# A change to a kernel

A Trainium2 kernel in raw Bass. Each change is traced through the code before it is run; then its result is given, and at the end why.

## The inputs

From the reference program:

~~~python
kernel_name = 'mk_dlrm_tower_d1_rec_r8_55f27a'
~~~

The reference program's inputs, by name, type and shape:

~~~text
r_dense_proj: float32 [2048, 128]
ids: int32 [2048, 26]
tbl_0: float32 [1000, 128]
tbl_1: float32 [1000, 128]
tbl_2: float32 [12500, 128]
tbl_3: float32 [1000, 128]
tbl_4: float32 [1250, 128]
tbl_5: float32 [125000, 128]
tbl_6: float32 [1250, 128]
tbl_7: float32 [12500, 128]
tbl_8: float32 [1000, 128]
tbl_9: float32 [1250, 128]
tbl_10: float32 [12500, 128]
tbl_11: float32 [1000, 128]
tbl_12: float32 [12500, 128]
tbl_13: float32 [1000, 128]
tbl_14: float32 [1250, 128]
tbl_15: float32 [1000, 128]
tbl_16: float32 [1250, 128]
tbl_17: float32 [12500, 128]
tbl_18: float32 [1000, 128]
tbl_19: float32 [12500, 128]
tbl_20: float32 [1000, 128]
tbl_21: float32 [1250, 128]
tbl_22: float32 [12500, 128]
tbl_23: float32 [1250, 128]
tbl_24: float32 [1000, 128]
tbl_25: float32 [1000, 128]
W_top1: float32 [607, 512]
b_top1: float32 [512]
W_top2: float32 [512, 256]
b_top2: float32 [256]
W_top3: float32 [256, 1]
~~~

## The kernel

This version passes the check below.

~~~python
from contextlib import ExitStack
import numpy as np
import concourse.bass as bass
from concourse import mybir
F32 = mybir.dt.float32
F32R = mybir.dt.float32r
I32 = mybir.dt.int32
ACT = mybir.ActivationFunctionType
ALU = mybir.AluOpType
P = 128
D = 128
TABLES = 26
VECS = TABLES + 1
LOOKUPS = 8
LOOK_ROWS = 1000
LOOK_K = 125
LOOK_CH = LOOK_ROWS // LOOK_K
UNIT_CH = LOOK_CH // 2
SLOTS = 4
GATHERS = TABLES - LOOKUPS
ROWS = 1 + GATHERS
ROW = 28
HALF = ROW // 2
FOLD = HALF - 1
QUAD = 32
PAIRS = VECS * (VECS - 1) // 2
CHUNKS = 3
CHUNK = PAIRS // CHUNKS
GROUP = 4
GROUPS = -(-ROWS // GROUP)
DVE_GROUPS = (2,)
ACT_GROUPS = (0, 1, 3, 4)
PARTS = LOOKUPS - 1
GRAM_PARTS = tuple(QUAD * n // PARTS for n in range(PARTS + 1))
H1, H2 = 512, 256
def pair_rows(fields):
    vector = [0] + [1 + f for f in fields]
    rows = []
    for i in range(FOLD):
        for p in range(VECS):
            a, b = (p, i + HALF) if p < i + HALF else (i, p - FOLD)
            a, b = sorted((vector[a], vector[b]))
            rows.append(a * VECS - a * (a + 1) // 2 + b - a - 1)
    return np.array(rows)
def build(nc, dense, ids, look_ids, tables, look_tables, w1_dense, w1_pairs, b1, w2, b2, w3,
          fold_mask, identity, row_numbers, out):
    batch = dense.shape[0]
    tiles = batch // P
    pairs = tiles // 2
    assert tiles % 2 == 0 and pairs >= 3 and len(tables) == GATHERS and GROUPS == 5
    PAIR = 2 * P
    with ExitStack() as ctx:
        def sb(name, shape, dt=F32):
            return ctx.enter_context(nc.sbuf_tensor(name, shape, dt))
        def psum(name, shape):
            return ctx.enter_context(nc.psum_tensor(name, shape, F32))
        def sem(name):
            return ctx.enter_context(nc.semaphore(name))
        ids_sb = [sb(f"ids{j}", [P, GATHERS], I32) for j in range(2)]
        vecs = [sb(f"vecs{j}", [P, ROWS, D]) for j in range(2)]
        vecs_T = [sb(f"vecs_T{j}", [D, P, ROW]) for j in range(2)]
        raw = [sb(f"raw{k}", [P, LOOK_CH * D]) for k in range(2)]
        look_hi = sb("look_hi", [LOOK_K, LOOKUPS, LOOK_CH, D], F32R)
        look_lo = sb("look_lo", [LOOK_K, LOOKUPS, LOOK_CH, D], F32R)
        assert LOOKUPS % 2 == 0 and LOOKUPS % SLOTS == 0
        STEP_IDS = LOOKUPS // 2
        step_ids = [sb(f"step_ids{a}", [P, STEP_IDS, PAIR], I32) for a in range(2)]
        onehot = sb("onehot", [LOOK_K, SLOTS, UNIT_CH, PAIR], F32R)
        looked = sb("looked", [D, LOOKUPS, PAIR])
        row_no = sb("row_no", [P, LOOK_CH])
        gram_rows = sb("gram_rows", [P, 2, FOLD, QUAD])
        pair_rows_sb = sb("pair_rows_sb", [P, PAIRS])
        dense_hi, dense_lo = sb("dense_hi", [D, PAIR], F32R), sb("dense_lo", [D, PAIR], F32R)
        pairs_hi, pairs_lo = sb("pairs_hi", [P, CHUNKS, PAIR], F32R), sb("pairs_lo", [P, CHUNKS, PAIR], F32R)
        h1_hi, h1_lo = sb("h1_hi", [P, H1 // P, PAIR], F32R), sb("h1_lo", [P, H1 // P, PAIR], F32R)
        h2_T = sb("h2_T", [P, H2 // P, PAIR])
        y_row = sb("y_row", [1, PAIR])
        w1_hi, w1_lo = sb("w1_hi", [P, 1 + CHUNKS, H1], F32R), sb("w1_lo", [P, 1 + CHUNKS, H1], F32R)
        w2_hi, w2_lo = sb("w2_hi", [P, H1 // P, H2], F32R), sb("w2_lo", [P, H1 // P, H2], F32R)
        b2_sb = sb("b2_sb", [P, H2 // P])
        w3_sb = sb("w3_sb", [P, H2 // P])
        ident = sb("ident", [P, P])
        mask = sb("mask", [P, FOLD, FOLD], I32)
        vec_dve = psum("vec_dve", [P, GROUP, P])
        vec_act = [psum(f"vec_act{j}", [P, GROUP, P]) for j in range(2)]
        gram = psum("gram", [P, QUAD, QUAD])
        small = psum("small", [P, 512])
        hid1 = psum("hid1", [P, 2, PAIR])
        hid1_end = gram[:, 0:QUAD // 2, :].rearrange("p g n -> p (g n)").rearrange("p (c b) -> p c b", c=2)
        look_ps = psum("look_ps", [D, 512])[:, 0:PAIR]
        pairs_ps = small[:, 0:CHUNKS * P].rearrange("p (c b) -> p c b", c=CHUNKS)
        hid2 = small[:, :].rearrange("p (c b) -> p c b", c=H2 // P)
        y_ps = small[0:1, 0:PAIR]
        ids_in = [sem(f"ids_in{j}") for j in range(2)]
        dense_in = [sem(f"dense_in{j}") for j in range(2)]
        gathered = [sem(f"gathered{j}") for j in range(2)]
        step_ids_in = [sem(f"step_ids_in{a}") for a in range(2)]
        raw_in = [sem(f"raw_in{k}") for k in range(2)]
        raw_high, raw_split = sem("raw_high"), sem("raw_split")
        onehot_made, onehot_used, looked_up, merged = sem("onehot_made"), sem("onehot_used"), sem("looked_up"), sem("merged")
        gather_begun, fold_begun = sem("gather_begun"), sem("fold_begun")
        ident_in, weights_in, mask_in, row_no_in = sem("ident_in"), sem("weights_in"), sem("mask_in"), sem("row_no_in")
        dve_set, w1d_summed = sem("dve_set"), sem("w1d_summed")
        turned_dve, turned_act = sem("turned_dve"), sem("turned_act")
        copied_dve, copied_act = sem("copied_dve"), sem("copied_act")
        dense_high, dense_split = sem("dense_high"), sem("dense_split")
        gram_ready, gram_turned = sem("gram_ready"), sem("gram_turned")
        half_copied, folded = sem("half_copied"), sem("folded")
        pairs_ready, pairs_high, pairs_split = sem("pairs_ready"), sem("pairs_high"), sem("pairs_split")
        h1_ready, h1_high, h1_split = sem("h1_ready"), sem("h1_high"), sem("h1_split")
        h2_ready, h2_copied = sem("h2_ready"), sem("h2_copied")
        y_ready, y_copied, y_out = sem("y_ready"), sem("y_copied"), sem("y_out")
        def at(n):
            return bass.ds(n * P, P)
        def two_parts(tile, k):
            return tile[0:k, :].rearrange("p (c n) -> p c n", c=2)
        def item_count(n):
            return 16 * (n // 2 + 1 + (n >= W1_PAIRS2 and n % 2 == W1_PAIRS2 % 2))
        def positive(n):
            return not isinstance(n, int) or n > 0
        W1_DENSE, W1_PAIRS01, W1_PAIRS2, W2 = range(LOOKUPS, LOOKUPS + 4)
        ITEMS = LOOKUPS + 4
        FIRST_TURN = 4
        def units(a):
            return [(i, (a * LOOKUPS + i) // 2, (a * LOOKUPS + i) % 2) for i in range(LOOKUPS)]
        with nc.Block() as block:
            @block.sync
            def _(sp):
                def load(t, j):
                    if positive(t - 1):
                        sp.wait_ge(turned_act, len(ACT_GROUPS) * (t - 1))
                    sp.dma_start(ids_sb[j][:, :], ids[at(t), :]).then_inc(ids_in[j], 16)
                    sp.dma_start(vecs[j][:, 0, :], dense[at(t), :]).then_inc(dense_in[j], 16)
                def load_step(s, a, pair):
                    if positive(s - 1):
                        sp.wait_ge(onehot_made, LOOKUPS * (s - 1))
                    first = a * LOOKUPS // 2
                    src = look_ids[first:first + STEP_IDS, bass.ds(pair * PAIR, PAIR)]
                    sp.dma_start(step_ids[a][:, :, :],
                                 src.unsqueeze(0).broadcast_to([P, STEP_IDS, PAIR])).then_inc(step_ids_in[a], 16)
                def load_raw(n):
                    if n >= 2:
                        sp.wait_ge(raw_split, n - 1)
                    if n < LOOKUPS:
                        dst, src = raw[n % 2][0:LOOK_K, :], look_tables[n].rearrange("(p c) d -> p (c d)", c=LOOK_CH)
                    elif n == W1_DENSE:
                        dst, src = two_parts(raw[n % 2], D), w1_dense.rearrange("(c k) n -> k c n", k=D)
                    elif n == W1_PAIRS01:
                        dst, src = two_parts(raw[n % 2], CHUNK), w1_pairs[0:2 * CHUNK, :].rearrange("(c k) n -> k c n", k=CHUNK)
                    elif n == W1_PAIRS2:
                        dst, src = raw[n % 2][0:CHUNK, 0:H1], w1_pairs[2 * CHUNK:3 * CHUNK, :]
                    else:
                        dst = raw[n % 2][:, :].rearrange("p (c n) -> p c n", c=H1 // P)
                        src = w2.rearrange("(c k) n -> k c n", k=P)
                    sp.dma_start(dst, src).then_inc(raw_in[n % 2], 16)
                load(0, 0)
                load_raw(0)
                sp.dma_start(row_no[:, :], row_numbers).then_inc(row_no_in, 16)
                load_step(0, 0, 0)
                load_raw(1)
                load_step(1, 1, 0)
                load(1, 1)
                sp.dma_start(ident[:, :], identity).then_inc(ident_in, 16)
                for n in range(2, LOOKUPS):
                    load_raw(n)
                load_step(2, 0, 1)
                sp.dma_start(mask[:, :, :].rearrange("p i q -> p (i q)"), fold_mask).then_inc(mask_in, 16)
                sp.dma_start(b2_sb[:, :], b2).then_inc(weights_in, 16)
                sp.dma_start(w3_sb[:, :], w3).then_inc(weights_in, 16)
                load_raw(W1_DENSE)
                load_raw(W1_PAIRS01)
                load_step(3, 1, 1)
                load(2, 0)
                load_raw(W1_PAIRS2)
                sp.dma_start(raw[W1_PAIRS2 % 2][CHUNK:CHUNK + 1, 0:H1], b1).then_inc(raw_in[W1_PAIRS2 % 2], 16)
                load(3, 1)
                load_raw(W2)
                with sp.Fori(2, pairs) as r:
                    load_step(2 * r, 0, r)
                    load_step(2 * r + 1, 1, r)
                    load(2 * r, 0)
                    load(2 * r + 1, 1)
                sp.wait_ge(y_out, 16 * pairs)
            @block.gpsimd
            def _(pool):
                def gather(t, j, n):
                    if positive(t - 1):
                        pool.wait_ge(turned_act, len(ACT_GROUPS) * (t - 1))
                    pool.wait_ge(ids_in[j], 16 * n)
                    pool.sem_inc(gather_begun, 1)
                    for k in range(GATHERS):
                        nc.gpsimd.indirect_dma_start(
                            out=vecs[j][:, 1 + k, :], out_offset=None, in_=tables[k],
                            in_offset=bass.IndirectOffsetOnAxis(ap=ids_sb[j][:, k:k + 1], axis=0),
                        ).then_inc(gathered[j], 16)
                gather(0, 0, 1)
                gather(1, 1, 1)
                with pool.Fori(1, pairs) as r:
                    gather(2 * r, 0, r + 1)
                    gather(2 * r + 1, 1, r + 1)
            @block.tensor
            def _(pe):
                def turn_group(t, j, q):
                    if q in DVE_GROUPS:
                        n = len(DVE_GROUPS) * t + DVE_GROUPS.index(q)
                        bank, ready, copied, free = vec_dve, turned_dve, copied_dve, n
                    else:
                        k = ACT_GROUPS.index(q)
                        n = len(ACT_GROUPS) * t + k
                        bank, ready, copied, free = vec_act[k % 2], turned_act, copied_act, n - 1
                    if positive(free):
                        pe.wait_ge(copied, free)
                    for v in range(q * GROUP, min(ROWS, (q + 1) * GROUP)):
                        last = nc.tensor.transpose(bank[:, v - q * GROUP, :], vecs[j][:, v, :], ident[:, :])
                    last.then_inc(ready, 1)
                def look_up(s, a, pair, i):
                    _, f, half = units(a)[i]
                    if isinstance(pair, int) and pair == 0 and half == 0:
                        pe.wait_ge(raw_split, f + 1)
                    pe.wait_ge(onehot_made, LOOKUPS * s + i + 1)
                    if half == 0 and positive(LOOKUPS * pair + f):
                        pe.wait_ge(looked_up, LOOKUPS * pair + f)
                    for c in range(UNIT_CH):
                        ch = half * UNIT_CH + c
                        nc.tensor.matmul(look_ps, look_hi[:, f, ch, :], onehot[:, i % SLOTS, c, :],
                                         start=ch == 0, stop=False)
                        last = nc.tensor.matmul(look_ps, look_lo[:, f, ch, :], onehot[:, i % SLOTS, c, :],
                                                start=False, stop=ch == LOOK_CH - 1)
                    last.then_inc(onehot_used, 1)
                def pairs_out(t, after=None):
                    pe.wait_ge(folded, t + 1)
                    if positive(t):
                        pe.wait_ge(pairs_split, t)
                    if after is not None:
                        pe.wait_ge(y_copied, after)
                    for c in range(CHUNKS):
                        last = nc.tensor.transpose(
                            pairs_ps[0:CHUNK, c, :],
                            pair_rows_sb[:, c * CHUNK:(c + 1) * CHUNK], ident[:, :])
                    last.then_inc(pairs_ready, 1)
                def split_product(psum_out, operands):
                    for n, (w_hi, w_lo, x_hi, x_lo, k, k_lo) in enumerate(operands):
                        nc.tensor.matmul(psum_out, w_lo[0:k], x_hi[0:k], start=n == 0, stop=False)
                        nc.tensor.matmul(psum_out, w_hi[0:k_lo], x_lo[0:k_lo], start=False, stop=False)
                        last = nc.tensor.matmul(psum_out, w_hi[0:k], x_hi[0:k],
                                                start=False, stop=n == len(operands) - 1)
                    return last
                def layer1(m, half, psum_out=hid1):
                    if half == 0:
                        pe.wait_ge(pairs_split, 2 * m + 2)
                        pe.wait_ge(dense_split, 2 * m + 2)
                    if psum_out is hid1 and positive(2 * m + half):
                        pe.wait_ge(h1_split, 2 * m + half)
                    for o in range(2):
                        cols = slice((2 * half + o) * P, (2 * half + o + 1) * P)
                        operands = [(w1_hi[:, 0, cols], w1_lo[:, 0, cols], dense_hi[:, :], dense_lo[:, :], D, D)]
                        for c in range(CHUNKS):
                            k = CHUNK + (c == CHUNKS - 1)
                            operands.append((w1_hi[:, 1 + c, cols], w1_lo[:, 1 + c, cols],
                                             pairs_hi[:, c, :], pairs_lo[:, c, :], k, CHUNK))
                        last = split_product(psum_out[:, o, :], operands)
                    last.then_inc(h1_ready, 1)
                def layer2(m, t):
                    pe.wait_ge(h1_split, 2 * m + 2)
                    pe.wait_ge(pairs_split, t)
                    for o in range(H2 // P):
                        cols = slice(o * P, (o + 1) * P)
                        last = split_product(hid2[:, o, :], [
                            (w2_hi[:, c, cols], w2_lo[:, c, cols], h1_hi[:, c, :], h1_lo[:, c, :], P, P)
                            for c in range(H1 // P)])
                    last.then_inc(h2_ready, 1)
                def layer3(m):
                    pe.wait_ge(h2_copied, m + 1)
                    for c in range(H2 // P):
                        last = nc.tensor.matmul(y_ps, w3_sb[:, c:c + 1], h2_T[:, c, :],
                                                start=c == 0, stop=c == H2 // P - 1)
                    last.then_inc(y_ready, 1)
                def gram_part(j, part):
                    for g in range(GRAM_PARTS[part], GRAM_PARTS[part + 1]):
                        for s in range(P // QUAD):
                            v = vecs_T[j][:, s * QUAD + g, :]
                            last = nc.tensor.matmul(
                                gram[s * QUAD:s * QUAD + VECS, g, 0:2 * FOLD], v[:, 0:VECS],
                                v.rearrange("d (h n) -> d h n", h=2)[:, :, 0:FOLD], start=True, stop=True)
                    return last
                def turn_rows(t, j, pair):
                    pe.wait_ge(dense_in[j], 16 * (pair + 1))
                    pe.wait_ge(gathered[j], 16 * GATHERS * (pair + 1))
                    for q in range(GROUPS):
                        turn_group(t, j, q)
                def wait_for_vecs(t):
                    pe.wait_ge(copied_dve, len(DVE_GROUPS) * (t + 1))
                    pe.wait_ge(copied_act, len(ACT_GROUPS) * (t + 1))
                    pe.wait_ge(merged, t + 1)
                    if positive(t):
                        pe.wait_ge(gram_turned, t)
                def tile(t, j, pair, first=False, mlp=True, look=True):
                    def unit(i):
                        if look:
                            look_up(t + 2, j, pair + 1, i)
                    if not first:
                        turn_rows(t, j, pair)
                        pairs_out(t - 1, after=pair - 1 if j == 0 and positive(pair - 1) else None)
                    unit(0)
                    if mlp and j == 0:
                        layer1(pair - 1, 0)
                    if mlp and j == 1:
                        layer2(pair - 1, t)
                    unit(1)
                    wait_for_vecs(t)
                    gram_part(j, 0)
                    if mlp and j == 0:
                        layer1(pair - 1, 1)
                    if mlp and j == 1:
                        layer3(pair - 1)
                    for part in range(1, PARTS):
                        unit(part + 1)
                        last = gram_part(j, part)
                    last.then_inc(gram_ready, 1)
                pe.wait_ge(ident_in, 16)
                pe.wait_ge(dve_set, 3)
                for i in range(LOOKUPS):
                    look_up(0, 0, 0, i)
                for i in range(LOOKUPS):
                    if i == FIRST_TURN:
                        turn_rows(0, 0, 0)
                    look_up(1, 1, 0, i)
                tile(0, 0, 0, first=True, mlp=False)
                tile(1, 1, 0, mlp=False)
                pe.wait_ge(raw_split, ITEMS)
                pe.wait_ge(weights_in, 2 * 16)
                with pe.Fori(1, pairs - 1) as r:
                    tile(2 * r, 0, r)
                    tile(2 * r + 1, 1, r)
                tile(tiles - 2, 0, pairs - 1, look=False)
                last = tiles - 1
                pairs_out(last - 1)
                layer2(pairs - 2, last)
                layer3(pairs - 2)
                turn_rows(last, 1, pairs - 1)
                wait_for_vecs(last)
                for part in range(PARTS):
                    end = gram_part(1, part)
                end.then_inc(gram_ready, 1)
                pairs_out(last, after=pairs - 1)
                layer1(pairs - 1, 0)
                pe.wait_ge(gram_turned, tiles)
                layer1(pairs - 1, 1, hid1_end)
                layer2(pairs - 1, tiles)
                layer3(pairs - 1)
            def copy_group(engine_copy, bank, j, q):
                lo, hi = q * GROUP, min(ROWS, (q + 1) * GROUP)
                return engine_copy(vecs_T[j][:, :, lo:hi].rearrange("d b v -> d v b"), bank[:, 0:hi - lo, :])
            @block.vector
            def _(dve):
                def turn(t):
                    dve.wait_ge(gram_ready, t + 1)
                    nc.vector.transpose(gram_rows[:, :, :, :].rearrange("p h n m -> p (h n m)"),
                                        gram[:, :, 0:2 * FOLD].rearrange("p g n -> p n g")).then_inc(gram_turned, 1)
                    block_ip = pair_rows_sb[:, :].rearrange("p (i m) -> p i m", i=FOLD)
                    dve.wait_ge(gram_turned, t + 1)
                    if positive(t):
                        dve.wait_ge(pairs_ready, t)
                    nc.vector.tensor_copy(block_ip, gram_rows[:, 1, :, 0:VECS]).then_inc(half_copied, 1)
                    dve.wait_ge(half_copied, t + 1)
                    dve.sem_inc(fold_begun, 1)
                    nc.vector.copy_predicated(block_ip[:, :, HALF:VECS], mask[:, :, :],
                                              gram_rows[:, 0, :, 1:HALF]).then_inc(folded, 1)
                def copy(t, j, k):
                    dve.wait_ge(turned_dve, len(DVE_GROUPS) * t + k + 1)
                    copy_group(nc.vector.tensor_copy, vec_dve, j, DVE_GROUPS[k]).then_inc(copied_dve, 1)
                def make_unit(s, a, i, f, half):
                    if positive(LOOKUPS * s + i + 1 - SLOTS):
                        dve.wait_ge(onehot_used, LOOKUPS * s + i + 1 - SLOTS)
                    for c in range(UNIT_CH):
                        ch = half * UNIT_CH + c
                        last = nc.vector.tensor_scalar(
                            onehot[:, i % SLOTS, c, :], step_ids[a][0:LOOK_K, f - a * LOOKUPS // 2, :],
                            row_no[0:LOOK_K, ch:ch + 1], None, ALU.is_equal)
                    last.then_inc(onehot_made, 1)
                def take_low(n, lo, hi, source):
                    dve.wait_ge(raw_high, n + 1)
                    return nc.vector.tensor_tensor(lo, source, hi.bitcast(F32), ALU.subtract).then_inc(raw_split, 1)
                def pairs_low(t, j):
                    dve.wait_ge(pairs_high, t + 1)
                    at_t = slice(j * P, (j + 1) * P)
                    nc.vector.tensor_tensor(pairs_lo[0:CHUNK, :, at_t], pairs_ps[0:CHUNK, :, :],
                                            pairs_hi[0:CHUNK, :, at_t].bitcast(F32), ALU.subtract).then_inc(pairs_split, 1)
                def dense_low(t, j):
                    dve.wait_ge(dense_high, t + 1)
                    at_t = slice(j * P, (j + 1) * P)
                    nc.vector.tensor_tensor(dense_lo[:, at_t], vecs_T[j][:, :, 0],
                                            dense_hi[:, at_t].bitcast(F32), ALU.subtract).then_inc(dense_split, 1)
                def h1_low(m, half, psum_in=hid1):
                    dve.wait_ge(h1_high, 2 * m + half + 1)
                    outs = slice(2 * half, 2 * half + 2)
                    nc.vector.scalar_tensor_tensor(out=h1_lo[:, outs, :], in0=psum_in[:, :, :], scalar=0.0,
                                                   in1=h1_hi[:, outs, :].bitcast(F32), op0=ALU.max,
                                                   op1=ALU.subtract).then_inc(h1_split, 1)
                def tile(t, j, pair, first=False, mlp=True, look=True):
                    made = units(j)
                    def unit(i):
                        if look:
                            make_unit(t + 2, j, *made[i])
                    if look:
                        dve.wait_ge(step_ids_in[j], 16 * (pair + 2))
                    unit(0)
                    unit(1)
                    if not first:
                        turn(t - 1)
                        copy(t, j, 0)
                        pairs_low(t - 1, 1 - j)
                    unit(2)
                    if j == 1:
                        dense_low(t - 1, 0)
                        dense_low(t, 1)
                    if mlp and j == 0:
                        h1_low(pair - 1, 0)
                    unit(3)
                    unit(4)
                    if mlp and j == 0:
                        h1_low(pair - 1, 1)
                    for i in range(5, LOOKUPS):
                        unit(i)
                nc.vector.memset(gram[:, 0:16, :], 0.0).then_inc(dve_set, 1)
                nc.vector.memset(gram[:, 16:32, :], 0.0).then_inc(dve_set, 1)
                nc.vector.memset(pairs_hi[96:P, CHUNKS - 1, :].bitcast(F32), 1.0).then_inc(dve_set, 1)
                dve.wait_ge(row_no_in, 16)
                for s in range(2):
                    dve.wait_ge(step_ids_in[s], 16)
                    for i, f, half in units(s):
                        if s == 1 and i == FIRST_TURN + 2:
                            copy(0, 0, 0)
                        make_unit(s, s, i, f, half)
                        if half == 0:
                            take_low(f, look_lo[:, f, :, :].rearrange("p c d -> p (c d)"),
                                     look_hi[:, f, :, :].rearrange("p c d -> p (c d)"), raw[f % 2][0:LOOK_K, :])
                tile(0, 0, 0, first=True, mlp=False)
                dve.wait_ge(mask_in, 16)
                both = raw[W1_DENSE % 2]
                dve.wait_ge(raw_in[W1_DENSE % 2], item_count(W1_DENSE))
                nc.vector.tensor_tensor(both[:, 0:H1], both[:, 0:H1], both[:, H1:2 * H1], ALU.add).then_inc(w1d_summed, 1)
                take_low(W1_DENSE, w1_lo[:, 0, :], w1_hi[:, 0, :], both[:, 0:H1])
                take_low(W1_PAIRS01, w1_lo[0:CHUNK, 1:3, :], w1_hi[0:CHUNK, 1:3, :],
                         two_parts(raw[W1_PAIRS01 % 2], CHUNK))
                tile(1, 1, 0, mlp=False)
                take_low(W1_PAIRS2, w1_lo[0:CHUNK + 1, 3, :], w1_hi[0:CHUNK + 1, 3, :],
                         raw[W1_PAIRS2 % 2][0:CHUNK + 1, 0:H1])
                take_low(W2, w2_lo[:, :, :].rearrange("p c n -> p (c n)"),
                         w2_hi[:, :, :].rearrange("p c n -> p (c n)"), raw[W2 % 2][:, :])
                with dve.Fori(1, pairs - 1) as r:
                    tile(2 * r, 0, r)
                    tile(2 * r + 1, 1, r)
                tile(tiles - 2, 0, pairs - 1, look=False)
                last = tiles - 1
                turn(last - 1)
                pairs_low(last - 1, 0)
                copy(last, 1, 0)
                dense_low(last - 1, 0)
                dense_low(last, 1)
                turn(last)
                pairs_low(last, 1)
                h1_low(pairs - 1, 0)
                h1_low(pairs - 1, 1, hid1_end)
            @block.scalar
            def _(act):
                def copy(t, j, k):
                    bank = vec_act[k % 2]
                    act.wait_ge(turned_act, len(ACT_GROUPS) * t + k + 1)
                    if k == 0 and positive(t - 1):
                        act.wait_ge(dense_split, t - 1)
                    copy_group(nc.scalar.copy, bank, j, ACT_GROUPS[k]).then_inc(copied_act, 1)
                def dense_to_high(t, j, copied):
                    act.wait_ge(copied_act, copied)
                    nc.scalar.copy(dense_hi[:, j * P:(j + 1) * P], vecs_T[j][:, :, 0]).then_inc(dense_high, 1)
                def pairs_to_high(t, j):
                    act.wait_ge(pairs_ready, t + 1)
                    nc.scalar.copy(pairs_hi[0:CHUNK, :, j * P:(j + 1) * P], pairs_ps[0:CHUNK, :, :]
                                   ).then_inc(pairs_high, 1)
                def relu1(m, half, psum_in=hid1):
                    act.wait_ge(h1_ready, 2 * m + half + 1)
                    nc.scalar.activation(h1_hi[:, 2 * half:2 * half + 2, :], psum_in[:, :, :], ACT.Relu).then_inc(h1_high, 1)
                def relu2(m):
                    act.wait_ge(h2_ready, m + 1)
                    nc.scalar.activation(h2_T[:, 0, :], hid2[:, 0, :], ACT.Relu, bias=b2_sb[:, 0:1])
                    nc.scalar.activation(h2_T[:, 1, :], hid2[:, 1, :], ACT.Relu,
                                         bias=b2_sb[:, 1:2]).then_inc(h2_copied, 1)
                def result(m):
                    act.wait_ge(y_ready, m + 1)
                    if positive(m):
                        act.wait_ge(y_out, 16 * m)
                    nc.scalar.copy(y_row[0:1, :], y_ps).then_inc(y_copied, 1)
                    act.wait_ge(y_copied, m + 1)
                    act.dma_start(out[0:1, bass.ds(m * PAIR, PAIR)], y_row[0:1, :]).then_inc(y_out, 16)
                def take_looked(s, a, pair, i):
                    _, f, half = units(a)[i]
                    if half == 1:
                        if f == 0 and positive(pair):
                            act.wait_ge(merged, 2 * pair)
                        act.wait_ge(onehot_used, LOOKUPS * s + i + 1)
                        nc.scalar.copy(looked[:, f, :], look_ps).then_inc(looked_up, 1)
                def merge(t, j, pair):
                    act.wait_ge(looked_up, LOOKUPS * (pair + 1))
                    nc.scalar.copy(vecs_T[j][:, :, ROWS:VECS].rearrange("d b v -> d v b"),
                                   looked[:, :, j * P:(j + 1) * P]).then_inc(merged, 1)
                def copies(t, j):
                    for k in range(len(ACT_GROUPS)):
                        copy(t, j, k)
                def merge_pair(pair):
                    merge(2 * pair, 0, pair)
                    merge(2 * pair + 1, 1, pair)
                def dense_pair(pair):
                    dense_to_high(2 * pair, 0, len(ACT_GROUPS) * 2 * pair + 1)
                    dense_to_high(2 * pair + 1, 1, len(ACT_GROUPS) * (2 * pair + 1) + 1)
                def tile(t, j, pair, first=False, mlp=True, look=True):
                    def unit(i):
                        if look:
                            take_looked(t + 2, j, pair + 1, i)
                    if not first:
                        copies(t, j)
                        pairs_to_high(t - 1, 1 - j)
                    unit(0)
                    if j == 0:
                        merge_pair(pair)
                        if mlp:
                            relu1(pair - 1, 0)
                    else:
                        dense_pair(pair)
                        if mlp:
                            relu2(pair - 1)
                    unit(1)
                    if mlp and j == 0:
                        relu1(pair - 1, 1)
                    if mlp and j == 1:
                        result(pair - 1)
                    for i in range(2, LOOKUPS):
                        unit(i)
                def take_high(n, hi, source):
                    act.wait_ge(raw_in[n % 2], item_count(n))
                    nc.scalar.copy(hi, source).then_inc(raw_high, 1)
                def table_to_high(k):
                    take_high(k, look_hi[:, k, :, :].rearrange("p c d -> p (c d)"), raw[k % 2][0:LOOK_K, :])
                ahead = LOOKUPS // 2
                for k in range(ahead):
                    table_to_high(k)
                for s in range(2):
                    for i, f, half in units(s):
                        if s == 1 and i == FIRST_TURN:
                            copies(0, 0)
                        take_looked(s, s, 0, i)
                        if half == 1 and f + ahead < LOOKUPS:
                            table_to_high(f + ahead)
                tile(0, 0, 0, first=True, mlp=False)
                act.wait_ge(w1d_summed, 1)
                take_high(W1_DENSE, w1_hi[:, 0, :], raw[W1_DENSE % 2][:, 0:H1])
                take_high(W1_PAIRS01, w1_hi[0:CHUNK, 1:3, :], two_parts(raw[W1_PAIRS01 % 2], CHUNK))
                act.wait_ge(dve_set, 3)
                act.wait_ge(weights_in, 2 * 16)
                tile(1, 1, 0, mlp=False)
                take_high(W1_PAIRS2, w1_hi[0:CHUNK + 1, 3, :], raw[W1_PAIRS2 % 2][0:CHUNK + 1, 0:H1])
                take_high(W2, w2_hi[:, :, :].rearrange("p c n -> p (c n)"), raw[W2 % 2][:, :])
                with act.Fori(1, pairs - 1) as r:
                    tile(2 * r, 0, r)
                    tile(2 * r + 1, 1, r)
                tile(tiles - 2, 0, pairs - 1, look=False)
                last = tiles - 1
                pairs_to_high(last - 1, 0)
                relu2(pairs - 2)
                result(pairs - 2)
                copies(last, 1)
                dense_pair(pairs - 1)
                pairs_to_high(last, 1)
                relu1(pairs - 1, 0)
                relu1(pairs - 1, 1, hid1_end)
                relu2(pairs - 1)
                result(pairs - 1)
def kernel(**inputs):
    import concourse.bacc as bacc
    from concourse.bass_utils import run_bass_kernel_spmd
    nc = bacc.Bacc("TRN2", target_bir_lowering=False, num_devices=1)
    w1 = np.asarray(inputs["W_top1"])
    dense = np.ascontiguousarray(inputs["r_dense_proj"])
    ids = np.asarray(inputs["ids"])
    small = [f for f in range(TABLES) if inputs[f"tbl_{f}"].shape[0] == LOOK_ROWS][:LOOKUPS]
    large = [f for f in range(TABLES) if f not in small]
    arrays = {
        "dense": dense,
        "ids": np.ascontiguousarray(ids[:, large]),
        "look_ids": np.ascontiguousarray(ids[:, small].T),
        "w1_dense": np.ascontiguousarray(np.concatenate([w1[0:D], w1[D + PAIRS:]], axis=0)),
        "w1_pairs": np.ascontiguousarray(w1[D:D + PAIRS][pair_rows(large + small)]),
        "b1": np.ascontiguousarray(np.asarray(inputs["b_top1"]).reshape(1, H1)),
        "w2": np.ascontiguousarray(inputs["W_top2"]),
        "b2": np.ascontiguousarray(np.asarray(inputs["b_top2"]).reshape(H2 // P, P).T),
        "w3": np.ascontiguousarray(np.asarray(inputs["W_top3"]).reshape(H2 // P, P).T),
        "fold_mask": np.ascontiguousarray(np.broadcast_to(
            np.triu(np.ones((FOLD, FOLD), np.int32)).reshape(1, -1), (P, FOLD * FOLD))),
        "identity": np.eye(P, dtype=np.float32),
        "row_numbers": np.arange(P * LOOK_CH, dtype=np.float32).reshape(P, LOOK_CH),
    }
    for f in range(TABLES):
        arrays[f"tbl_{f}"] = np.ascontiguousarray(inputs[f"tbl_{f}"])
    ap = {name: nc.dram_tensor(name, a.shape, mybir.dt.from_np(a.dtype), kind="ExternalInput").ap()
          for name, a in arrays.items()}
    out = nc.dram_tensor("y", (1, dense.shape[0]), F32, kind="ExternalOutput").ap()
    build(nc, ap["dense"], ap["ids"], ap["look_ids"], [ap[f"tbl_{f}"] for f in large],
          [ap[f"tbl_{f}"] for f in small], ap["w1_dense"], ap["w1_pairs"], ap["b1"], ap["w2"], ap["b2"],
          ap["w3"], ap["fold_mask"], ap["identity"], ap["row_numbers"], out)
    r = run_bass_kernel_spmd(nc, [arrays], core_ids=[0])
    return r.results[0]["y"].reshape(dense.shape[0], 1)
~~~

## The check

Each version is built for the chip and then run in the instruction-level simulator with its race detector on. The run must end, and the outputs must be finite and agree with the reference within bounds. A version can fail by a data race, a semaphore race, a deadlock, NaN or inf, wrong values, a read of memory that it has not written, or a refusal by the build. The simulator fills memory that was never written with NaN and refuses most reads of bytes that still belong to an earlier tile. The race detector takes semaphore waits and drains, with what follows from them, as order. Queue order serves between TensorE's matmuls and transposes, except in the row-tile case below; on another engine it does not order a compute instruction's write after an earlier compute instruction's read, whatever the distance. It also counts as data races, when nothing orders them, two engines on one PSUM bank and 32-partition quadrant, reads included; two matmuls from different row tiles of one tiling mode into one bank and quadrant; and two Pool instructions in which different Q7 cores both read or both write the same 16 partitions, the cores being counted from each operand's start partition. A wait on an engine's compute instruction covers its earlier compute instructions. Most reads of SBUF or PSUM bytes last written under another tensor's name are refused, padding included.

## Change 1, to the kernel above

~~~diff
--- before.py
+++ after.py
@@ -16,6 +16,7 @@
 LOOK_K = 125
 LOOK_CH = LOOK_ROWS // LOOK_K
 UNIT_CH = LOOK_CH // 2
+RAWS = 3
 SLOTS = 4
 GATHERS = TABLES - LOOKUPS
 ROWS = 1 + GATHERS
@@ -30,7 +31,7 @@
 GROUPS = -(-ROWS // GROUP)
 DVE_GROUPS = (2,)
 ACT_GROUPS = (0, 1, 3, 4)
-PARTS = LOOKUPS - 1
+PARTS = LOOKUPS // 2
 GRAM_PARTS = tuple(QUAD * n // PARTS for n in range(PARTS + 1))
 H1, H2 = 512, 256
 def pair_rows(fields):
@@ -59,7 +60,7 @@
         ids_sb = [sb(f"ids{j}", [P, GATHERS], I32) for j in range(2)]
         vecs = [sb(f"vecs{j}", [P, ROWS, D]) for j in range(2)]
         vecs_T = [sb(f"vecs_T{j}", [D, P, ROW]) for j in range(2)]
-        raw = [sb(f"raw{k}", [P, LOOK_CH * D]) for k in range(2)]
+        raw = [sb(f"raw{k}", [P, LOOK_CH * D]) for k in range(RAWS)]
         look_hi = sb("look_hi", [LOOK_K, LOOKUPS, LOOK_CH, D], F32R)
         look_lo = sb("look_lo", [LOOK_K, LOOKUPS, LOOK_CH, D], F32R)
         assert LOOKUPS % 2 == 0 and LOOKUPS % SLOTS == 0
@@ -91,12 +92,25 @@
         pairs_ps = small[:, 0:CHUNKS * P].rearrange("p (c b) -> p c b", c=CHUNKS)
         hid2 = small[:, :].rearrange("p (c b) -> p c b", c=H2 // P)
         y_ps = small[0:1, 0:PAIR]
+        W1_DENSE, W1_PAIRS01, W1_PAIRS2, W2 = range(LOOKUPS, LOOKUPS + 4)
+        ITEMS = LOOKUPS + 4
+        def parts(n):
+            if n < LOOKUPS:
+                return look_hi[:, n, :, :], look_lo[:, n, :, :]
+            return {W1_DENSE: (w1_hi[:, 0:1, :], w1_lo[:, 0:1, :]),
+                    W1_PAIRS01: (w1_hi[0:CHUNK, 1:3, :], w1_lo[0:CHUNK, 1:3, :]),
+                    W1_PAIRS2: (w1_hi[0:CHUNK + 1, 3:4, :], w1_lo[0:CHUNK + 1, 3:4, :]),
+                    W2: (w2_hi[:, :, :], w2_lo[:, :, :])}[n]
+        def raw_as(n, k, chunks, width):
+            return raw[n % RAWS][0:k, 0:chunks * width].rearrange("p (c n) -> p c n", c=chunks)
+        def raw_part(n):
+            return raw_as(n, *parts(n)[0].shape)
         ids_in = [sem(f"ids_in{j}") for j in range(2)]
         dense_in = [sem(f"dense_in{j}") for j in range(2)]
         gathered = [sem(f"gathered{j}") for j in range(2)]
         step_ids_in = [sem(f"step_ids_in{a}") for a in range(2)]
-        raw_in = [sem(f"raw_in{k}") for k in range(2)]
-        raw_high, raw_split = sem("raw_high"), sem("raw_split")
+        item_in = [sem(f"item_in{n}") for n in range(ITEMS)]
+        item_high, item_split = sem("item_high"), sem("item_split")
         onehot_made, onehot_used, looked_up, merged = sem("onehot_made"), sem("onehot_used"), sem("looked_up"), sem("merged")
         gather_begun, fold_begun = sem("gather_begun"), sem("fold_begun")
         ident_in, weights_in, mask_in, row_no_in = sem("ident_in"), sem("weights_in"), sem("mask_in"), sem("row_no_in")
@@ -112,24 +126,21 @@
         y_ready, y_copied, y_out = sem("y_ready"), sem("y_copied"), sem("y_out")
         def at(n):
             return bass.ds(n * P, P)
-        def two_parts(tile, k):
-            return tile[0:k, :].rearrange("p (c n) -> p c n", c=2)
-        def item_count(n):
-            return 16 * (n // 2 + 1 + (n >= W1_PAIRS2 and n % 2 == W1_PAIRS2 % 2))
         def positive(n):
             return not isinstance(n, int) or n > 0
-        W1_DENSE, W1_PAIRS01, W1_PAIRS2, W2 = range(LOOKUPS, LOOKUPS + 4)
-        ITEMS = LOOKUPS + 4
         FIRST_TURN = 4
         def units(a):
             return [(i, (a * LOOKUPS + i) // 2, (a * LOOKUPS + i) % 2) for i in range(LOOKUPS)]
         with nc.Block() as block:
             @block.sync
             def _(sp):
-                def load(t, j):
+                def load_ids(t, j, n):
+                    if positive(n):
+                        sp.wait_ge(gathered[j], 16 * GATHERS * n)
+                    sp.dma_start(ids_sb[j][:, :], ids[at(t), :]).then_inc(ids_in[j], 16)
+                def load_dense(t, j):
                     if positive(t - 1):
                         sp.wait_ge(turned_act, len(ACT_GROUPS) * (t - 1))
-                    sp.dma_start(ids_sb[j][:, :], ids[at(t), :]).then_inc(ids_in[j], 16)
                     sp.dma_start(vecs[j][:, 0, :], dense[at(t), :]).then_inc(dense_in[j], 16)
                 def load_step(s, a, pair):
                     if positive(s - 1):
@@ -138,48 +149,48 @@
                     src = look_ids[first:first + STEP_IDS, bass.ds(pair * PAIR, PAIR)]
                     sp.dma_start(step_ids[a][:, :, :],
                                  src.unsqueeze(0).broadcast_to([P, STEP_IDS, PAIR])).then_inc(step_ids_in[a], 16)
-                def load_raw(n):
-                    if n >= 2:
-                        sp.wait_ge(raw_split, n - 1)
-                    if n < LOOKUPS:
-                        dst, src = raw[n % 2][0:LOOK_K, :], look_tables[n].rearrange("(p c) d -> p (c d)", c=LOOK_CH)
-                    elif n == W1_DENSE:
-                        dst, src = two_parts(raw[n % 2], D), w1_dense.rearrange("(c k) n -> k c n", k=D)
-                    elif n == W1_PAIRS01:
-                        dst, src = two_parts(raw[n % 2], CHUNK), w1_pairs[0:2 * CHUNK, :].rearrange("(c k) n -> k c n", k=CHUNK)
-                    elif n == W1_PAIRS2:
-                        dst, src = raw[n % 2][0:CHUNK, 0:H1], w1_pairs[2 * CHUNK:3 * CHUNK, :]
-                    else:
-                        dst = raw[n % 2][:, :].rearrange("p (c n) -> p c n", c=H1 // P)
-                        src = w2.rearrange("(c k) n -> k c n", k=P)
-                    sp.dma_start(dst, src).then_inc(raw_in[n % 2], 16)
-                load(0, 0)
-                load_raw(0)
+                def load_item(n, dst, src):
+                    if n >= RAWS:
+                        sp.wait_ge(item_split, n - RAWS + 1)
+                    sp.dma_start(dst, src).then_inc(item_in[n], 16)
+                def load_table(f):
+                    load_item(f, raw_part(f), look_tables[f].rearrange("(p c) d -> p c d", c=LOOK_CH))
+                load_ids(0, 0, 0)
                 sp.dma_start(row_no[:, :], row_numbers).then_inc(row_no_in, 16)
                 load_step(0, 0, 0)
-                load_raw(1)
+                load_table(0)
+                load_ids(1, 1, 0)
+                sp.dma_start(ident[:, :], identity).then_inc(ident_in, 16)
+                load_table(1)
+                load_dense(0, 0)
+                load_table(2)
                 load_step(1, 1, 0)
-                load(1, 1)
-                sp.dma_start(ident[:, :], identity).then_inc(ident_in, 16)
-                for n in range(2, LOOKUPS):
-                    load_raw(n)
-                load_step(2, 0, 1)
+                load_dense(1, 1)
+                load_table(3)
                 sp.dma_start(mask[:, :, :].rearrange("p i q -> p (i q)"), fold_mask).then_inc(mask_in, 16)
                 sp.dma_start(b2_sb[:, :], b2).then_inc(weights_in, 16)
                 sp.dma_start(w3_sb[:, :], w3).then_inc(weights_in, 16)
-                load_raw(W1_DENSE)
-                load_raw(W1_PAIRS01)
+                for f in range(4, LOOKUPS):
+                    load_table(f)
+                load_item(W1_DENSE, raw_as(W1_DENSE, D, 2, H1), w1_dense.rearrange("(c k) n -> k c n", k=D))
+                load_ids(2, 0, 1)
+                load_step(2, 0, 1)
+                load_item(W1_PAIRS01, raw_part(W1_PAIRS01),
+                          w1_pairs[0:2 * CHUNK, :].rearrange("(c k) n -> k c n", k=CHUNK))
+                load_dense(2, 0)
+                load_item(W1_PAIRS2, raw_as(W1_PAIRS2, CHUNK, 1, H1)[:, 0, :], w1_pairs[2 * CHUNK:3 * CHUNK, :])
+                load_item(W1_PAIRS2, raw_part(W1_PAIRS2)[CHUNK:CHUNK + 1, 0, :], b1)
+                load_item(W2, raw_part(W2), w2.rearrange("(c k) n -> k c n", k=P))
+                load_ids(3, 1, 1)
                 load_step(3, 1, 1)
-                load(2, 0)
-                load_raw(W1_PAIRS2)
-                sp.dma_start(raw[W1_PAIRS2 % 2][CHUNK:CHUNK + 1, 0:H1], b1).then_inc(raw_in[W1_PAIRS2 % 2], 16)
-                load(3, 1)
-                load_raw(W2)
+                load_dense(3, 1)
                 with sp.Fori(2, pairs) as r:
+                    load_ids(2 * r, 0, r)
                     load_step(2 * r, 0, r)
+                    load_dense(2 * r, 0)
+                    load_ids(2 * r + 1, 1, r)
                     load_step(2 * r + 1, 1, r)
-                    load(2 * r, 0)
-                    load(2 * r + 1, 1)
+                    load_dense(2 * r + 1, 1)
                 sp.wait_ge(y_out, 16 * pairs)
             @block.gpsimd
             def _(pool):
@@ -216,7 +227,7 @@
                 def look_up(s, a, pair, i):
                     _, f, half = units(a)[i]
                     if isinstance(pair, int) and pair == 0 and half == 0:
-                        pe.wait_ge(raw_split, f + 1)
+                        pe.wait_ge(item_split, f + 1)
                     pe.wait_ge(onehot_made, LOOKUPS * s + i + 1)
                     if half == 0 and positive(LOOKUPS * pair + f):
                         pe.wait_ge(looked_up, LOOKUPS * pair + f)
@@ -302,20 +313,24 @@
                         turn_rows(t, j, pair)
                         pairs_out(t - 1, after=pair - 1 if j == 0 and positive(pair - 1) else None)
                     unit(0)
+                    unit(1)
                     if mlp and j == 0:
                         layer1(pair - 1, 0)
                     if mlp and j == 1:
                         layer2(pair - 1, t)
-                    unit(1)
                     wait_for_vecs(t)
                     gram_part(j, 0)
+                    unit(2)
                     if mlp and j == 0:
                         layer1(pair - 1, 1)
                     if mlp and j == 1:
                         layer3(pair - 1)
+                    unit(3)
                     for part in range(1, PARTS):
-                        unit(part + 1)
                         last = gram_part(j, part)
+                        if part < PARTS - 1:
+                            unit(2 * part + 2)
+                            unit(2 * part + 3)
                     last.then_inc(gram_ready, 1)
                 pe.wait_ge(ident_in, 16)
                 pe.wait_ge(dve_set, 3)
@@ -327,7 +342,7 @@
                     look_up(1, 1, 0, i)
                 tile(0, 0, 0, first=True, mlp=False)
                 tile(1, 1, 0, mlp=False)
-                pe.wait_ge(raw_split, ITEMS)
+                pe.wait_ge(item_split, ITEMS)
                 pe.wait_ge(weights_in, 2 * 16)
                 with pe.Fori(1, pairs - 1) as r:
                     tile(2 * r, 0, r)
@@ -378,9 +393,10 @@
                             onehot[:, i % SLOTS, c, :], step_ids[a][0:LOOK_K, f - a * LOOKUPS // 2, :],
                             row_no[0:LOOK_K, ch:ch + 1], None, ALU.is_equal)
                     last.then_inc(onehot_made, 1)
-                def take_low(n, lo, hi, source):
-                    dve.wait_ge(raw_high, n + 1)
-                    return nc.vector.tensor_tensor(lo, source, hi.bitcast(F32), ALU.subtract).then_inc(raw_split, 1)
+                def take_low(n):
+                    dve.wait_ge(item_high, n + 1)
+                    hi, lo = parts(n)
+                    nc.vector.tensor_tensor(lo, raw_part(n), hi.bitcast(F32), ALU.subtract).then_inc(item_split, 1)
                 def pairs_low(t, j):
                     dve.wait_ge(pairs_high, t + 1)
                     at_t = slice(j * P, (j + 1) * P)
@@ -433,21 +449,17 @@
                             copy(0, 0, 0)
                         make_unit(s, s, i, f, half)
                         if half == 0:
-                            take_low(f, look_lo[:, f, :, :].rearrange("p c d -> p (c d)"),
-                                     look_hi[:, f, :, :].rearrange("p c d -> p (c d)"), raw[f % 2][0:LOOK_K, :])
+                            take_low(f)
+                dve.wait_ge(item_in[W1_DENSE], 16)
+                both = raw_as(W1_DENSE, D, 2, H1)
+                nc.vector.tensor_tensor(both[:, 0, :], both[:, 0, :], both[:, 1, :], ALU.add).then_inc(w1d_summed, 1)
                 tile(0, 0, 0, first=True, mlp=False)
                 dve.wait_ge(mask_in, 16)
-                both = raw[W1_DENSE % 2]
-                dve.wait_ge(raw_in[W1_DENSE % 2], item_count(W1_DENSE))
-                nc.vector.tensor_tensor(both[:, 0:H1], both[:, 0:H1], both[:, H1:2 * H1], ALU.add).then_inc(w1d_summed, 1)
-                take_low(W1_DENSE, w1_lo[:, 0, :], w1_hi[:, 0, :], both[:, 0:H1])
-                take_low(W1_PAIRS01, w1_lo[0:CHUNK, 1:3, :], w1_hi[0:CHUNK, 1:3, :],
-                         two_parts(raw[W1_PAIRS01 % 2], CHUNK))
+                take_low(W1_DENSE)
+                take_low(W1_PAIRS01)
                 tile(1, 1, 0, mlp=False)
-                take_low(W1_PAIRS2, w1_lo[0:CHUNK + 1, 3, :], w1_hi[0:CHUNK + 1, 3, :],
-                         raw[W1_PAIRS2 % 2][0:CHUNK + 1, 0:H1])
-                take_low(W2, w2_lo[:, :, :].rearrange("p c n -> p (c n)"),
-                         w2_hi[:, :, :].rearrange("p c n -> p (c n)"), raw[W2 % 2][:, :])
+                take_low(W1_PAIRS2)
+                take_low(W2)
                 with dve.Fori(1, pairs - 1) as r:
                     tile(2 * r, 0, r)
                     tile(2 * r + 1, 1, r)
@@ -520,6 +532,7 @@
                         copies(t, j)
                         pairs_to_high(t - 1, 1 - j)
                     unit(0)
+                    unit(1)
                     if j == 0:
                         merge_pair(pair)
                         if mlp:
@@ -528,37 +541,35 @@
                         dense_pair(pair)
                         if mlp:
                             relu2(pair - 1)
-                    unit(1)
+                    unit(2)
                     if mlp and j == 0:
                         relu1(pair - 1, 1)
                     if mlp and j == 1:
                         result(pair - 1)
-                    for i in range(2, LOOKUPS):
+                    for i in range(3, LOOKUPS):
                         unit(i)
-                def take_high(n, hi, source):
-                    act.wait_ge(raw_in[n % 2], item_count(n))
-                    nc.scalar.copy(hi, source).then_inc(raw_high, 1)
-                def table_to_high(k):
-                    take_high(k, look_hi[:, k, :, :].rearrange("p c d -> p (c d)"), raw[k % 2][0:LOOK_K, :])
+                def take_high(n):
+                    act.wait_ge(item_in[n], 16 * (2 if n == W1_PAIRS2 else 1))
+                    nc.scalar.copy(parts(n)[0], raw_part(n)).then_inc(item_high, 1)
                 ahead = LOOKUPS // 2
                 for k in range(ahead):
-                    table_to_high(k)
+                    take_high(k)
                 for s in range(2):
                     for i, f, half in units(s):
                         if s == 1 and i == FIRST_TURN:
                             copies(0, 0)
                         take_looked(s, s, 0, i)
                         if half == 1 and f + ahead < LOOKUPS:
-                            table_to_high(f + ahead)
+                            take_high(f + ahead)
                 tile(0, 0, 0, first=True, mlp=False)
                 act.wait_ge(w1d_summed, 1)
-                take_high(W1_DENSE, w1_hi[:, 0, :], raw[W1_DENSE % 2][:, 0:H1])
-                take_high(W1_PAIRS01, w1_hi[0:CHUNK, 1:3, :], two_parts(raw[W1_PAIRS01 % 2], CHUNK))
+                take_high(W1_DENSE)
+                take_high(W1_PAIRS01)
                 act.wait_ge(dve_set, 3)
                 act.wait_ge(weights_in, 2 * 16)
                 tile(1, 1, 0, mlp=False)
-                take_high(W1_PAIRS2, w1_hi[0:CHUNK + 1, 3, :], raw[W1_PAIRS2 % 2][0:CHUNK + 1, 0:H1])
-                take_high(W2, w2_hi[:, :, :].rearrange("p c n -> p (c n)"), raw[W2 % 2][:, :])
+                take_high(W1_PAIRS2)
+                take_high(W2)
                 with act.Fori(1, pairs - 1) as r:
                     tile(2 * r, 0, r)
                     tile(2 * r + 1, 1, r)
~~~

### Trace

1. Hunks in order.
 - `RAWS = 3`; `PARTS` 7 to 4, so `GRAM_PARTS` becomes (0, 8, 16, 24, 32).
 - `raw` gets three buffers.
 - New `parts`, `raw_as`, `raw_part`; twelve `item_in`, plus `item_high`, `item_split`; `raw_in`, `raw_high`, `raw_split` go.
 - `two_parts` and `item_count` go; SP `load` splits into `load_ids` (waits on `gathered`) and `load_dense` (waits on `turned_act`).
 - `load_item`/`load_table` replace `load_raw`; SP order is rewritten.
 - PE: `look_up` waits on `item_split`; `tile` moves `unit(1)` ahead of `layer1`/`layer2` and spreads the units over four parts.
 - DVE: `take_low(n)`; the w1_dense sum moves before `tile(0, ...)`.
 - ACT: `take_high(n)`; `tile` moves `unit(1)` ahead of `merge_pair`, and `unit(2)` ahead of the second `relu1`.

2. Does the third raw buffer fit? Bytes per partition: ids 144, vecs 19456, vecs_T 28672, raw 12288, look_hi and look_lo 65536, step_ids 8192, onehot 16384, looked 8192, row_no 32, gram_rows 3328, pair_rows_sb 1404, dense 2048, pairs 6144, h1 8192, h2_T 2048, y_row 1024, w1 16384, w2 8192, b2 and w3 16, ident 512, mask 676. The sum is 208864. The Trainium skill's page on SBUF gives about 208 KiB usable, 212992 bytes, so some 4 KiB remains and small padding fits. Semaphores come to about 55 of the 256 on the core, of which some are reserved.

3. Are the new views well formed? `parts(f)[0]` is [125, 8, 128], and `raw_as` takes 8*128 = 1024 columns, the full buffer. W1_DENSE gives [128, 1, 512], W1_PAIRS01 [117, 2, 512], W1_PAIRS2 [118, 1, 512], W2 [128, 4, 256]. Sources match: the table as `p c d`, and b1 as [1, 512] into row 117. Every byte read for W1_PAIRS2 is written by its two DMAs, and ACT waits for 32 on `item_in[10]`. Shapes hold.

4. Can a load overwrite a raw buffer still in use? Item n goes to buffer n % 3 after `item_split >= n - 2`, meaning that `take_low(n - 3)` has completed. That low had waited `item_high >= n - 2`, so ACT's read is covered as well. For item 8 (buffer 2, previously item 5) the wait is 6. For item 10 (buffer 1, previously 7) it is 8, on both DMAs. For item 11 (buffer 2, previously 8) it is 9, so the summed weights have been consumed. The w1_dense sum waits `item_in[8] >= 16`; ACT waits on `w1d_summed`. Ordered throughout.

5. Does `load_ids` protect `ids_sb`? For (2, 0, 1) it waits `gathered[0] >= 288`, the completion of all 18 gathers reading that buffer. For r = 2 it waits 576. The gathers themselves still wait on `turned_act` before writing `vecs`, and `load_dense` keeps that wait for row 0. No gap here.

6. Does start-up make progress? ACT issues `take_high(0..3)`; item 3 needs `item_split >= 1`, from DVE `take_low(0)`, which needs `item_high >= 1` and only `make_unit` of unit 0 before it. Later, `take_high(4)` follows `take_looked` of f = 0, which needs `onehot_used >= 2`; PE reaches that with `item_split >= 1`. Item 4 needs split 2, and DVE gives that at unit 2 with no wait on `onehot_used`. The pattern advances up to item 7. At s = 1, i = 4, PE turns tile 0 with `gathered[0]` at 288, and ACT copies before `take_looked` of i = 4. DVE copies at i = 6: `make_unit` at i = 4 and 5 need `onehot_used` 9 and 10, already reached before the turn at 12. Start-up ends with `looked_up` = 8 and `merged` = 0.

7. SP after start-up: item 8 waits split 6; `load_step(2, 0, 1)` waits `onehot_made >= 8`. So DVE's `item_in[8]` wait and, in `tile(0, ...)`, `step_ids_in[0] >= 32` are both met.

8. ACT now enters `tile(0, 0, 0, first=True, mlp=False)`, with `look=True`. The new order is `unit(0)`, `unit(1)`, then `merge_pair(pair)`. `unit(i)` calls `take_looked(2, 0, 1, i)`. `units(0)[0]` is (0, 0, 0): half 0, nothing issued. `units(0)[1]` is (1, 0, 1): f = 0, half = 1. With pair = 1 it reaches `if f == 0 and positive(pair): act.wait_ge(merged, 2 * pair)`, a wait for `merged >= 2`.

9. Who can raise `merged` to 2? The only increment is in `merge`, `...then_inc(merged, 1)`, called only by `merge_pair`. At this point no `merge_pair` has been issued: start-up calls only `take_high`, `take_looked` and `copies`. The first `merge_pair(0)`, which would give merged = 2, stands just after `unit(1)` in the same ACT program. ACT's instruction stream is in order, so the wait blocks the merges it needs. In the earlier order `merge_pair(0)` came between `unit(0)` and `unit(1)`, meeting the wait. The count 2 is thus right and only the position has changed.

10. Could another engine or an earlier branch release it? PE's `tile(0, ...)` does `unit(0)`, `unit(1)`, then `wait_for_vecs(0)` with `merged >= 1`, and stops there. DVE produces one-hots until `onehot_used` holds it, since PE has stopped at 18. After its first tile DVE would also need `item_high >= 9`, which ACT's later `take_high(W1_DENSE)` gives. SP stops at `item_split >= 9` for W2. Nothing outside ACT touches `merged`. The circle is closed on every schedule.

11. Remaining places. PE's four-part schedule issues units 0, 1, 2, 3, then 4, 5 after part 1 and 6, 7 after part 2: all eight, in order. `last` is the gram matmul of part 3, since `unit` does not rebind it. Every g from 0 to 31 is covered. PE's `unit(2)` would need `looked_up` from f = 0, which ACT supplies in `unit(1)`, consistent apart from the merge. ACT's `unit(2)` is half 0 and issues nothing.

12. Weighing. Space, shapes, raw reuse, ids reuse and start-up all close. The moved ACT `unit(1)` waits for two merges issued behind it on its own queue, in the first pipelined tile, with no branch that avoids it. No race or bad value was found on the way to that point. The forecast is a hang in ACT's `tile(0, 0, 0)`, with PE, DVE and SP stalled behind it.

Verdict before the run: it deadlocks (chance of passing: 2 in 100).

### Result

The version deadlocked.

~~~text
DeadlockException: Deadlock detected!
simulate(): machine quiescent with 48 timeline(s) still parked — deadlock:
  core 0 I-2334: parked on SemWait { wait: SyncWait { sync_type: semaphore, id: 123, ant_name: Some("onehot_used"), wait_mode: sem_ge_imm, wait_value: Some(19), wait_reg: None }, receive_overhead_ns: 7 }
  core 0 I-2672: parked on SemWait { wait: SyncWait { sync_type: semaphore, id: 125, ant_name: Some("merged"), wait_mode: sem_ge_imm, wait_value: Some(2), wait_reg: None }, receive_overhead_ns: 4 }
  core 0 I-352: parked on SemWait { wait: SyncWait { sync_type: semaphore, id: 135, ant_name: Some("turned_act"), wait_mode: sem_ge_reg, wait_value: None, wait_reg: Some("Pool_tmp_348") }, receive_overhead_ns: 8 }
[cut]
~~~

## Trying a fix

Step 9 found it: `merged` parked at 2 is that wait; `onehot_used` 19 is DVE's `make_unit` for i = 6, PE having stopped at 18. The list is cut. `merge_pair` must precede ACT's `unit(1)`; lowering the count would expose `looked` to overwriting.

~~~diff
--- before.py
+++ after.py
@@ -533,7 +533,8 @@
                         pairs_to_high(t - 1, 1 - j)
                     unit(0)
+                    if j == 0:
+                        merge_pair(pair)
                     unit(1)
                     if j == 0:
-                        merge_pair(pair)
                         if mlp:
                             relu1(pair - 1, 0)
~~~

At `tile(0, 0, 0)` start-up has left `looked_up` at 8, so both merges run and `merged` reaches 2 before `unit(1)` waits for it. PE then gets `merged >= 1` and, at its `unit(2)`, `looked_up >= 9`. Later pairs repeat the order, and `unit(1)` still precedes `relu1` and `dense_pair`. No count or space changes. The remaining risk is a fault in the rewritten loads that the hang hid; recounting their waits shows none. Chance of passing: 92 in 100.

The patched version passed the check.

The patched version passed, with no run on a chip. The patch cures the fault: both merges are again issued before the wait that counts them. It gives up, in ACT's even tiles alone, the placing of `unit(1)` ahead of `merge_pair`; the rest of the change stays. No other `tile` call needs mending, since all share these lines. The rewritten loads and PE's four-part order passed only together.

## Why change 1 failed

The deciding rule is in the code: an engine cannot pass a wait whose only increments it issues later. The original kernel was protected because `merge_pair(pair)` stood between ACT's `unit(0)` and `unit(1)`, so a pair's merges were issued before `looked` was refilled. In the `else` branch no merge is issued, and `unit(1)` may stand ahead of `dense_pair`. The circle holds in every schedule, so a chip would hang too (not run).

The trace in hindsight. Steps 8 and 9 decided it, and they hold. Step 10 closes the circle, and its 18 for `onehot_used` agrees with the parked wait for 19. The SBUF sum recounts to 208864 bytes and the semaphores to 55. The patched version keeps the third raw buffer, the `load_ids` waits, the item semaphores and PE's four-part order, so the check accepts the places that steps 2 to 7 and 11 closed.

To carry over. When a helper call is moved earlier in an engine's program, expand the waits inside it for every call that moves, and check that no increment the count still needs is issued only later by that same engine.
